# A change to a kernel

A Trainium2 kernel in raw Bass. Each change is traced through the code before it is run; then its result is given, and at the end why.

## The inputs

From the reference program:

~~~python
kernel_name = 'mk_prb_d1_jaxref_r4_4aa810'
~~~

The reference program's inputs, by name, type and shape:

~~~text
L0_attn_hidden_states: float32 [4, 1024, 512]
L0_attn_Wq: float32 [512, 2048]
L0_attn_bq: float32 [2048]
L0_attn_Wcmp: float32 [512, 1]
L0_attn_bcmp: float32 [1]
L0_attn_Wk: float32 [512, 128]
L0_attn_bk: float32 [128]
L0_attn_Wv: float32 [512, 128]
L0_attn_bv: float32 [128]
L0_attn_Wlk: float32 [512, 2048]
L0_attn_blk: float32 [2048]
L0_attn_Wlv: float32 [512, 2048]
L0_attn_blv: float32 [2048]
L0_attn_qn_w: float32 [128]
L0_attn_kn_w: float32 [128]
L0_attn_Wo: float32 [2048, 512]
L0_attn_bo: float32 [512]
L0_ffn_input2: float32 [512, 512]
L0_ffn_scale: float32 []
L0_ffn_scale1: float32 []
~~~

## The kernel

This version passes the check below. Parts that the changes do not touch are left out, as marked.

~~~python
from contextlib import ExitStack
import concourse.bass as bass
from concourse import mybir
F32 = mybir.dt.float32
F32R = mybir.dt.float32r
BF16 = mybir.dt.bfloat16
F8 = mybir.dt.float8e4
ALU = mybir.AluOpType
ACT = mybir.ActivationFunctionType
NB, SEQ, HID, NH, D = 4, 1024, 512, 16, 128
NT = SEQ // 128
KT = HID // 128
NG = NH // 2
NU = NB * NG * NT
NTT = NB * NT
NEG = -1e30
GONE = -3e38
BIG = 3.4e38
RMS_EPS = 128 * 1e-6
SQD = float(D) ** 0.5
XR, QR = 4, 2
C_ID, C_MK, C_MG, C_SEL, C_M32, C_N = 0, 128, 512, 640, 672, 704
AHEAD = 9
FIRST_TILES = 7
FIRST, LAST = -AHEAD, NU + 6
SIGNALS = (
    "tr qk v s pt c wo xt bc et kv ct ff "
    "kscale hi_qk p sq el es put_v hi_c wohi hi_x b8 ew put_et css hi_ck c8 "
    "lo_qk rs raw t1 krest add ngr mc m8 ttr mr nm lo_c acc wolo bs ba xv xn wl dg lo_x "
    "eg re wm init nb cke cm crest cadd cks lo_ck bl rsc isc wk tab rs0 "
    "r4 rstd ckp norm t2 sh split bo bo0 ones newck e8 s8 sub sqs qb qd qs qn q8 "
    "d_c d_s d_g d_3 d_t d_kv d_w0 d_w1 d_k0 d_k1 d_ko d_q0 d_q1 d_v0 d_v1 d_h d_b0 d_b1 d_xs d_i0 d_i1 d_is "
    "d_r0 d_r1 d_r2 d_r3 d_r4 d_r5 d_r6 d_r7 "
    "d_a0 d_a1 d_a2 d_a3 d_a4 d_a5 d_a6 d_a7 d_o0 d_o1 d_o2 d_o3 d_o4 d_o5 d_o6 d_o7"
).split()
def units_of(u):
    return [u] if u % 8 == 0 else [u - 1, u] if u % 2 == 0 else [u, u - 1]
def width(u):
    return 32 * (u % 8 + 1)
def nloc(u):
    return 128 if u % 8 == 0 else 256
def first_key(u):
    return 128 if u % 8 == 0 else 0
def pblocks(u):
    return ([0] if u % 8 == 0 else [0, 1]) + ([2] if u % 8 < 4 else [2, 3])
def unit_at(s, lag):
    return s - lag if 0 <= s - lag < NU else None
def tile_base(t):
    return t - AHEAD if t < 8 else 64 * (t // 8 - 1) + 9 + 7 * (t % 8)
LAGS = {"stats": (0, 0, 0), "power": (0, 0, 0), "norm": (1, 1, 1), "turn": (2, 2, 3), "hi": (2, 2, 3), "lo": (2, 2, 3),
        "max": (2, 2, 3), "ew": (3, 3, 4), "wm": (3, 3, 4), "et": (3, 4, 6), "park": (3, 3, 4)}
BLOCK_LAGS = {"kv": (4, 5, 7), "put": (4, 5, 7), "rope": (5, 5, 7), "turn": (6, 7, 9), "hi": (6, 7, 9), "lo": (6, 7, 9)}
def tile_at(s, stage):
    for t in range(NTT):
        if tile_base(t) + LAGS[stage][min(t // 4, 2)] == s:
            return t
    return None
def block_at(s, stage):
    for k in range(NTT // 4):
        if tile_base(4 * k + 3) + BLOCK_LAGS[stage][min(k, 2)] == s:
            return k
    return None
def ffn_base(t):
    return 10 + 7 * t if t < 8 else tile_base(t) + 5
FFN_ORDER = sorted(range(NTT), key=ffn_base)
def ffn_pos(t):
    return FFN_ORDER.index(t)
def ffn_at(s, lag):
    for t in range(NTT):
        if ffn_base(t) + lag == s:
            return t
    return None
def weight_chunks():
    out = [("w", 0, c, c - AHEAD) for c in range(6)]
    for s in range(64):
        gi, i = s // 8, s % 8
        if i == 4:
            out += [("o", gi, 0, s), ("o", gi, 1, s)]
        if i != 4 and i != 7 and gi + 1 < NG:
            out.append(("w", gi + 1, i if i < 4 else i - 1, s))
    return out
CHUNKS = weight_chunks()
KEPT = 16 * 2 * 6
LANDED = []
for _q, (_kind, _, _c, _) in enumerate(CHUNKS):
    LANDED.append((LANDED[_q - 2] if _q >= 2 else 0) + (2 if _kind == "w" and _c < 4 else 1))
def w_index(gi, c):
    return gi * 6 + c
def o_index(gi, c):
    return gi * 2 + c
def build(nc, x, Wq, bq, Wcmp, bcmp, Wk, bk, Wv, bv, Wlk, blk, Wlv, blv, qnw, knw, Wo, bo,
          W2, sc0, sc1, consts, tabs, ctabs, out):
    ctx = ExitStack()
    def sb(name, shape, dt=F32):
        return ctx.enter_context(nc.sbuf_tensor(name, shape, dt))
    def ps(name, shape):
        return ctx.enter_context(nc.psum_tensor(name, shape, F32))
    with ctx:
        S = {name: ctx.enter_context(nc.semaphore("s_" + name)) for name in SIGNALS}
# ... lines 100 to 121 left out
        P = sb("P", [128, 2, 2, 512])
# ... lines 123 to 132 left out
        xt = sb("xt", [128, XR, 512])
        q8 = sb("q8", [128, QR, 512], BF16)
# ... lines 135 to 139 left out
        w2q = sb("w2q", [128, KT, 512], BF16)
        et = sb("et", [128, KT, 128])
# ... lines 142 to 151 left out
        xs = nc.dram_tensor("xs", (NTT, 2, 128, 512), F32, kind="Internal").ap()
        kept = nc.dram_tensor("kept", (NG, 6, 2, 128, 512), F32, kind="Internal").ap()
        kepto = nc.dram_tensor("kepto", (NG, 2, 2, 128, 512), F32, kind="Internal").ap()
        inis = nc.dram_tensor("inis", (NTT, 128, 512), F32, kind="Internal").ap()
# ... lines 156 to 158 left out
        wm = sb("wm", [128, 32])
# ... lines 160 to 176 left out
        bT = ps("bT", [128, 512])
        bS2 = ctx.enter_context(nc.psum_tensor("bS", [128, 2, 512], F32))
        bS = [bS2[:, 0], bS2[:, 1]]
        bP = [ps("bP0", [128, 512]), ps("bP1", [128, 512])]
        bY = ps("bY", [128, 512])
        ident = cst[:, C_ID:C_ID + 128]
        def flat(ap):
            return ap.rearrange("p a b c -> p (a b c)")
        def pair(ap):
            return ap.rearrange("p a b -> p (a b)")
        def f32(ap):
            return ap.bitcast(F32)
        def rows(t):
            return acc[:, t, :] if t < 8 else ini[:, t % 2, :]
        def rows_loaded(e, t):
            if t < 8:
                e.wait_ge(S["d_a%d" % t], 16)
            else:
                e.wait_ge(S["d_i%d" % (t % 2)], 16 * ((t - 8) // 2 + 3))
        def slot8(t):
            return min(t, NT)
        def bc(ap, n):
            return ap.rearrange("(a n) -> a n", a=1).broadcast_to([128, n])
        def qk_of(w, u):
            p = 2 - u % 2
            return w[:, :, 0:p + 1:p, :]
        def logits_of(t):
            return (bY if t >= FIRST_TILES else bS[1])[:, 0:128]
        def bias_of(u, h):
            n = 2 * (u // 8 % NG) + h
            return blT[:, n:n + 1]
        def mask_of(u):
            a = C_MK + 128 * (u % 8 > 0 and u % 2 == 0)
            return cst[:, a:a + nloc(u)]
        def w_halves(gi, c):
            w = gi % 2
            if c < 4:
                return wh[:, w, c, 0:512], wl[:, w, c, 0:512]
            k0 = 2 * (c - 4)
            return wh[:, w, k0:k0 + 2, 512:768], wl[:, w, k0:k0 + 2, 512:768]
        def kept_of(g, c, n):
            return kept[g, c, n] if c < 4 else kept[g, c, n].rearrange("p (k n) -> p k n", k=2)
        def weights_there(e, gi, parts):
            if gi < NG:
                e.wait_ge(S["split"], w_index(gi, parts[-1]) + 1)
            else:
                e.wait_ge(S["d_%s%d" % ("q" if parts[0] == 0 else "v", gi % 2)], 32 * len(parts) * (gi // 2 - 3))
        def wo_there(e, gi):
            if gi < NG:
                e.wait_ge(S["wolo"], o_index(gi, 1) + 1)
            else:
                e.wait_ge(S["d_h"], 64 * (gi - NG + 1))
        def run_sync(e):
# ... lines 230 to 251 left out
            def keep(gi, c):
                e.wait_ge(S["split"], w_index(gi, c) + 1)
                for n, half in enumerate(w_halves(gi, c)):
                    e.dma_start(kept_of(gi, c, n), f32(half)).then_inc(S["d_k%d" % (gi % 2)], 16)
            def keep_wo(gi, c):
                e.wait_ge(S["wolo"], o_index(gi, c) + 1)
                e.dma_start(kepto[gi, c, 0], f32(woh[:, c, :])).then_inc(S["d_ko"], 16)
                e.dma_start(kepto[gi, c, 1], f32(wol[:, c, :])).then_inc(S["d_ko"], 16)
            def fetch_w(gi, c):
                if c == 0:
                    e.wait_ge(S["qk"], 8 * (gi - 1))
                    e.wait_ge(S["v"], 8 * (gi - 1))
                    for w in range(2):
                        e.wait_ge(S["d_k%d" % w], KEPT * NG // 2)
                landed = S["d_%s%d" % ("q" if c < 4 else "v", gi % 2)]
                for n, half in enumerate(w_halves(gi, c)):
                    e.dma_start(f32(half), kept_of(gi % NG, c, n)).then_inc(landed, 16)
            def fetch_wo(gi):
                e.wait_ge(S["wo"], 8 * gi)
                e.wait_ge(S["d_ko"], 16 * 4 * NG)
                for c in range(2):
                    e.dma_start(f32(woh[:, c, :]), kepto[gi % NG, c, 0]).then_inc(S["d_h"], 16)
                    e.dma_start(f32(wol[:, c, :]), kepto[gi % NG, c, 1]).then_inc(S["d_h"], 16)
            def load_bias(gi):
                g = gi % NG
                if gi >= 2:
                    e.wait_ge(S["raw"], 8 * (gi - 1))
                for j, w in enumerate((bq, blk)):
                    for h in range(2):
                        o = g * 256 + h * 128
                        src = w[o:o + 128].rearrange("(a d) -> a d", a=1).broadcast_to([128, 128])
                        e.dma_start(br[:, gi % 2, h, j, :], src).then_inc(S["d_b%d" % (gi % 2)], 16)
            def load_acc(t):
                i = t % 8
                if t < 8:
                    e.dma_start(acc[:, i, :], x[0, i * 128:(i + 1) * 128, :]).then_inc(S["d_a%d" % i], 16)
                    return
                e.wait_ge(S["d_is"], 16 * (t - 7))
                e.wait_ge(S["d_o%d" % i], 16 * (t // 8))
                e.dma_start(acc[:, i, :], inis[t]).then_inc(S["d_a%d" % i], 16)
            def load_w2(kt):
                if kt >= 2:
                    e.wait_ge(S["c8"], kt - 1)
                e.dma_start(ini[:, kt % 2, :], W2[kt * 128:(kt + 1) * 128, :]).then_inc(S["d_i%d" % (kt % 2)], 16)
            def load_ini(t):
                if t < 10:
                    e.wait_ge(S["c8"], KT)
                else:
                    e.wait_ge(S["d_is"], 16 * (t - 9))
                e.dma_start(ini[:, t % 2, :], x[t // 8, (t % 8) * 128:(t % 8 + 1) * 128, :]).then_inc(
                    S["d_i%d" % (t % 2)], 16)
            def park_ini(t):
                e.wait_ge(S["init"], ffn_pos(t) + 1)
                e.dma_start(inis[t], ini[:, t % 2, :]).then_inc(S["d_is"], 16)
            def park_x(t):
                e.wait_ge(S["lo_x"], t + 1)
                e.dma_start(xs[t, 0], pair(f32(xsh[:, :, :]))).then_inc(S["d_xs"], 16)
                e.dma_start(xs[t, 1], pair(f32(xsl[:, :, :]))).then_inc(S["d_xs"], 16)
            def fetch_x(t):
                u = t // 8 * 64 - 8 + t % 8
                e.wait_ge(S["qk"], u + 1)
                e.wait_ge(S["v"], u + 1)
                e.wait_ge(S["d_xs"], 32 * (t - 7))
                e.dma_start(pair(f32(xh[:, t % 8])), xs[t, 0]).then_inc(S["d_r%d" % (t % 8)], 16)
                e.dma_start(pair(f32(xl[:, t % 8])), xs[t, 1]).then_inc(S["d_r%d" % (t % 8)], 16)
            def store(u):
                b, i = u // 64, u % 8
                if b == 0:
                    e.wait_ge(S["bo0"], i + 1)
                else:
                    e.wait_ge(S["acc"], u + 1)
                e.dma_start(out[b, i * 128:(i + 1) * 128, :], acc[:, i, :]).then_inc(S["d_o%d" % i], 16)
# ... lines 324 to 350 left out
            e.dma_start(blT[:, :], blv.rearrange("(h d) -> d h", d=128),
                        allow_slow_non_contiguous=True).then_inc(S["d_3"], 16)
            qnext = 6
            for s in range(FIRST, LAST):
# ... lines 355 to 358 left out
                if tile_at(s, "park") is not None and tile_at(s, "park") >= 8:
                    park_x(tile_at(s, "park"))
                if u6 is not None and (u6 // 8) % 8 == 7 and s < NU:
                    store(u6)
                if u8 is not None and (u8 // 8) % 8 == 7 and u8 + 8 < NU:
                    load_acc(u8 // 64 * 8 + 8 + u8 % 8)
                if u2 is not None and (u2 // 8) % 8 == 7 and u2 + 8 < NU:
                    fetch_x(u2 // 64 * 8 + 8 + u2 % 8)
                while qnext < len(CHUNKS) and CHUNKS[qnext][3] <= s + 1:
                    load_chunk(qnext)
                    qnext += 1
                for kind, gi, c, split_at in CHUNKS:
                    if kind == "w" and max(split_at, 0) + 2 == s:
                        keep(gi, c)
                    if kind == "o" and split_at + 1 == s:
                        keep_wo(gi, c)
                if s >= 56 and s % 8 < 6 and s // 8 + 1 < NU // 8:
                    fetch_w(s // 8 + 1, s % 8)
                if s % 8 == 6 and 0 < s // 8 + 1 < NU // 8:
                    load_bias(s // 8 + 1)
                if 2 <= s < 2 + KT:
                    load_w2(s - 2)
                t = ffn_at(s, 5)
                if t is not None and t >= 8:
                    park_ini(t)
                t = tile_at(s + 1, "stats")
                if t is not None and t >= 8:
                    load_ini(t)
            for u in range(NU - 7, NU):
                store(u)
            for i in range(NT):
                e.wait_ge(S["d_o%d" % i], 16 * NB)
        def run_tensor(e):
            free = {"T": None, "Y": None, "V": None}
            def x_there(u):
                if u < 8:
                    e.wait_ge(S["lo_x"], u + 1)
                elif u // 8 % NG == 0:
                    e.wait_ge(S["d_r%d" % (u % 8)], 32 * (u // 64))
            def proj_qk(u, half):
                gi, i, w = u // 8, u % 8, u // 8 % 2
# ... lines 400 to 411 left out
                if half == 1:
                    last.then_inc(S["qk"], 1)
            def proj_v(u):
                gi, i, w = u // 8, u % 8, u // 8 % 2
                if free["V"]:
                    e.wait_ge(S["lo_c"], free["V"])
                if i == 0:
                    weights_there(e, gi, (4, 5))
                x_there(u)
                for kt in range(KT):
# ... lines 422 to 425 left out
                    last = e.matmul(bVC[:, 0:256], al, b, start=False, stop=kt == KT - 1)
                last.then_inc(S["v"], 1)
            def tr(u):
                e.wait_ge(S["kscale"], u + 1)
                if free["T"]:
                    e.wait_ge(S[free["T"][0]], free["T"][1])
                for k in range(4):
                    last = e.transpose(bT[:, k * 128:(k + 1) * 128], raw[:, u % 2, k // 2, k % 2, :], ident)
                last.then_inc(S["tr"], 1)
                free["T"] = ("lo_qk", u + 1)
            def scores(u, h):
                b, i, C = u // 64, u % 8, width(u)
                if h == 0:
                    e.wait_ge(S["lo_qk"], u + 1)
                    if u == 0:
                        e.wait_ge(S["eg"], FIRST_TILES)
                    if b == 0 and i % 4 == 0:
                        e.wait_ge(S["lo_ck"], i // 4 + 1)
                    if i % 4 == 0 and b:
                        e.wait_ge(S["newck"], 2 * b - 1 + i // 4)
                if u >= 1:
                    e.wait_ge(S["es"], 2 * (u - 1) + h + 1)
                a, b_ = first_key(u), 256 + C
                q_, ql_ = qkh[:, h, 0, :], qkl[:, h, 0, :]
                kh = qkh[:, h, 1:5, :].rearrange("p a c -> p (a c)")[:, a:b_]
                kl = qkl[:, h, 1:5, :].rearrange("p a c -> p (a c)")[:, a:b_]
                e.matmul(bS[h][:, a:b_], q_, kh, start=True, stop=False)
                e.matmul(bS[h][:, a:b_], q_, kl, start=False, stop=False)
                e.matmul(bS[h][:, a:b_], ql_, kh, start=False, stop=True).then_inc(S["s"], 1)
            def turn_p(u, h):
                a = 2 * u + h
                e.wait_ge(S["norm"], a + 1)
                if a >= 2:
                    e.wait_ge(S["p"], a - 1)
                for n, k in enumerate(pblocks(u)):
                    last = e.transpose(bP[h][:, n * 128:(n + 1) * 128], P[:, u % 2, h, k * 128:(k + 1) * 128], ident)
                last.then_inc(S["pt"], 1)
            def values(u, h):
                b, i = u // 64, u % 8
                ts_ = units_of(u)
                if h == 0:
                    e.wait_ge(S["p"], 2 * u + 2)
                    e.wait_ge(S["put_v"], min(u + 3, NU))
                    if u + 3 >= NU:
                        e.wait_ge(S["lo_c"], u)
                    if i % 4 == 0:
                        e.wait_ge(S["css"], 2 * b + i // 4 + 1)
                    for n in range(i // 4 + 1):
                        c = slice((len(ts_) + n) * 128, (len(ts_) + n + 1) * 128)
                        e.matmul(bVC[:, 256:512], cv[:, b % 2, n, :], pt[:, :, c], start=n == 0, stop=False)
                dst = bVC[:, 256 + h * 128:384 + h * 128]
                for n, t in enumerate(ts_):
                    last = e.matmul(dst, v_[:, t % 4, h, :], pt[:, h, n * 128:(n + 1) * 128],
                                    start=False, stop=n == len(ts_) - 1 and h == 1)
                last.then_inc(S["c"], 1)
                free["V"] = u + 1
            def out_proj(u, h):
                if h == 0:
                    e.wait_ge(S["lo_c"], u + 1)
                    e.wait_ge(S[free["Y"][0]], free["Y"][1])
                    if u % 8 == 0:
                        wo_there(e, u // 8)
# ... lines 488 to 491 left out
                if h == 1:
                    last.then_inc(S["wo"], 1)
                    free["Y"] = ("acc", u + 1)
            def turn_x(t):
                e.wait_ge(S["xn"], t + 1)
                if free["T"]:
                    e.wait_ge(S[free["T"][0]], free["T"][1])
                for kt in range(KT):
                    last = e.transpose(bT[:, kt * 128:(kt + 1) * 128], xt[:, t % XR, kt * 128:(kt + 1) * 128], ident)
                last.then_inc(S["xt"], 1)
                free["T"] = ("lo_x", t + 1)
            def logits(t):
                e.wait_ge(S["dg"], t + 1)
                if t >= FIRST_TILES:
                    e.wait_ge(S[free["Y"][0]], free["Y"][1])
                    free["Y"] = ("eg", t + 1)
                elif t:
                    e.wait_ge(S["eg"], t)
                e.matmul(logits_of(t), minus1[:, :], dg[:, :], start=True, stop=True).then_inc(S["bc"], 1)
            def entries(t):
                e.wait_ge(S["wm"], t + 1)
                if free["Y"]:
                    e.wait_ge(S[free["Y"][0]], free["Y"][1])
                for kt in range(KT):
                    last = e.matmul(bY[:, kt * 32:(kt + 1) * 32], xt[:, t % XR, kt * 128:(kt + 1) * 128], wm[:, :],
                                    start=True, stop=True)
                last.then_inc(S["et"], 1)
                free["Y"] = ("put_et", t + 1)
            def ckv(k):
                e.wait_ge(S["put_et"], 4 * k + 4)
                e.wait_ge(S[free["Y"][0]], free["Y"][1])
                if k == 0:
                    e.wait_ge(S["d_kv"], 16 * 4)
                    e.wait_ge(S["nb"], 1)
                for kt in range(KT):
                    e.matmul(bY[:, 0:256], et[:, kt, :], wkv[:, kt, :], start=kt == 0, stop=False)
                e.matmul(bY[:, 0:256], minus1[0:1, :], bkv[:, :], start=False, stop=True).then_inc(S["kv"], 1)
                free["Y"] = ("css", k + 1)
            def turn_ck(k):
                e.wait_ge(S["cks"], k + 1)
                e.wait_ge(S[free["T"][0]], free["T"][1])
                e.transpose(bT[:, 0:128], ckr[:, 0:128], ident).then_inc(S["ct"], 1)
                free["T"] = ("lo_ck", k + 1)
            def ffn(t):
                e.wait_ge(S["q8"], 4 + ffn_pos(t) + 1)
                e.wait_ge(S[free["Y"][0]], free["Y"][1])
                for kt in range(KT):
                    last = e.matmul(bY[:, :], q8[:, ffn_pos(t) % QR, kt * 128:(kt + 1) * 128], w2q[:, kt, :],
                                    start=kt == 0, stop=kt == KT - 1)
                last.then_inc(S["ff"], 1)
                free["Y"] = ("init", ffn_pos(t) + 1)
            e.wait_ge(S["d_c"], 16)
            for s in range(FIRST, 0):
                if tile_at(s, "turn") is not None:
                    turn_x(tile_at(s, "turn"))
                    logits(tile_at(s, "turn"))
                if tile_at(s, "et") is not None:
                    entries(tile_at(s, "et"))
                if block_at(s, "kv") is not None:
                    ckv(block_at(s, "kv"))
            for s in range(LAST):
                u0, u1, u2, u3, u4, u5 = (unit_at(s, lag) for lag in range(6))
                if u0 is not None:
                    proj_qk(u0, 0)
                if block_at(s, "turn") is not None:
                    turn_ck(block_at(s, "turn"))
                if tile_at(s, "turn") is not None:
                    turn_x(tile_at(s, "turn"))
                if u2 is not None:
                    scores(u2, 0)
                    scores(u2, 1)
                if block_at(s, "kv") is not None:
                    ckv(block_at(s, "kv"))
                if tile_at(s, "et") is not None:
                    entries(tile_at(s, "et"))
                if ffn_at(s, 3) is not None:
                    ffn(ffn_at(s, 3))
                if u4 is not None:
                    values(u4, 0)
                    values(u4, 1)
                if tile_at(s, "turn") is not None:
                    logits(tile_at(s, "turn"))
                if u0 is not None:
                    proj_qk(u0, 1)
                if u1 is not None:
                    tr(u1)
                if u5 is not None:
                    out_proj(u5, 0)
                    out_proj(u5, 1)
                if u3 is not None:
                    turn_p(u3, 0)
                    turn_p(u3, 1)
                if u1 is not None:
                    proj_v(u1)
        def run_scalar(e):
            def hi_qk(u):
                e.wait_ge(S["tr"], u + 1)
                if u >= 1:
                    e.wait_ge(S["s"], 2 * (u - 1) + 2)
                e.activation(qk_of(qkh, u), bT[:, :].rearrange("p (h k c) -> p h k c", h=2, k=2),
                             ACT.Copy).then_inc(S["hi_qk"], 1)
            def put_p(u, h):
                n = len(pblocks(u)) * 128
                e.wait_ge(S["pt"], 2 * u + h + 1)
                if u >= 1:
                    e.wait_ge(S["c"], 2 * (u - 1) + h + 1)
                e.activation(pt[:, h, 0:n], bP[h][:, 0:n], ACT.Copy).then_inc(S["p"], 1)
            def squares(u):
                e.wait_ge(S["raw"], u + 1)
                if u >= 1:
                    e.wait_ge(S["sqs"], u)
                e.activation(sq[:, :, 0:128], raw[:, u % 2].rearrange("p a b c -> p (a b) c"), ACT.Square).then_inc(S["sq"], 1)
            def kscale(u):
                e.wait_ge(S["r4"], u + 1)
                e.wait_ge(S["add"], u + 1)
                e.wait_ge(S["krest"], u + 1)
                for h in range(2):
                    k_ = raw[:, u % 2, h, 1, :]
                    last = e.activation(k_, k_, ACT.Copy, scale=r4[:, u % 4, 2 * h + 1:2 * h + 2])
                last.then_inc(S["kscale"], 1)
            def exp_l(u, h):
                pl = P[:, u % 2, h, 0:nloc(u)]
                e.wait_ge(S["nm"], u + 1)
                e.activation(pl, pl, ACT.Exp, scale=r4[:, u % 4, 2 * h:2 * h + 1], bias=nm[:, u % 4, h, 1:2],
                             accum_out=su[:, u % 4, h, 1:2]).then_inc(S["el"], 1)
            def exp_8(u, h):
                e.wait_ge(S["nm"], u + 1)
                if u >= 2:
                    e.wait_ge(S["mr"], 2 * (u - 2) + 2)
                    e.wait_ge(S["s8"], u - 1)
                e.activation(e8[:, u % 2, h, :], mm[:, u % 4, h, 0:8], ACT.Exp, scale=r4[:, u % 4, 2 * h:2 * h + 1],
                             bias=nm[:, u % 4, h, 0:1]).then_inc(S["e8"], 1)
            def exp_s(u, h):
                C = width(u)
                e.wait_ge(S["nm"], u + 1)
                if u >= 2:
                    e.wait_ge(S["sub"], u - 1)
                e.activation(es[:, u % 2, h, 0:C], bS[h][:, 256:256 + C], ACT.Exp,
                             scale=r4[:, u % 4, 2 * h:2 * h + 1], bias=nm[:, u % 4, h, 0:1]).then_inc(S["es"], 1)
            def put_v(u):
                e.wait_ge(S["v"], u + 1)
                if u >= 3:
                    e.wait_ge(S["c"], 2 * (u - 3) + 2)
                e.activation(pair(v_[:, u % 4]), bVC[:, 0:256], ACT.Copy).then_inc(S["put_v"], 1)
            def hi_c(u):
                e.wait_ge(S["c"], 2 * u + 2)
                if u >= 2:
                    e.wait_ge(S["wo"], u - 1)
                if u == 0:
                    e.wait_ge(S["bl"], 1)
                for h in range(2):
                    last = e.activation(ch[:, u % 2, h, :], bVC[:, 256 + h * 128:384 + h * 128], ACT.Identity,
                                        bias=bias_of(u, h))
                last.then_inc(S["hi_c"], 1)
            def hi_wo(q):
                gi, c = CHUNKS[q][1:3]
                e.wait_ge(S["d_w%d" % (q % 2)], 16 * LANDED[q])
                if gi >= 1:
                    e.wait_ge(S["wo"], 8 * gi)
                    e.wait_ge(S["d_ko"], 64 * gi)
                e.activation(woh[:, c, :], wr[:, q % 2, :], ACT.Copy).then_inc(S["wohi"], 1)
            def hi_x(t):
                e.wait_ge(S["xt"], t + 1)
                if t >= 9:
                    e.wait_ge(S["d_xs"], 32 * (t - 8))
                dst = xh[:, t] if t < 8 else xsh[:, :, :]
                e.activation(pair(dst), bT[:, :], ACT.Copy).then_inc(S["hi_x"], 1)
            def cast_x(t):
                if t >= 8:
                    e.wait_ge(S["qd"], KT + (ffn_pos(t - 1) + 1 if t > 8 else 0))
                if t == 0:
                    e.wait_ge(S["isc"], 1)
                e.activation(a8[:, slot8(t), :], bT[:, :], ACT.Copy, scale=isc[:, 0:1], saturate=False)
                e.activation(b8[:, slot8(t), :], bT[:, :], ACT.Copy, scale=isc[:, 2:3],
                             saturate=False).then_inc(S["b8"], 1)
            def cast_w2(kt):
                e.wait_ge(S["d_i%d" % (kt % 2)], 16 * (kt // 2 + 1))
                if kt:
                    e.wait_ge(S["qd"], kt)
                e.activation(a8[:, NT, :], ini[:, kt % 2, :], ACT.Copy, scale=isc[:, 1:2], saturate=False)
                e.activation(b8[:, NT, :], ini[:, kt % 2, :], ACT.Copy, scale=isc[:, 3:4], saturate=False).then_inc(S["c8"], 1)
            def diagonal(t):
                e.wait_ge(S["wl"], t + 1)
                if t == 0:
                    e.wait_ge(S["d_c"], 16)
                if t >= 1:
                    e.wait_ge(S["bc"], t)
                e.activation(dg[:, :], ident, ACT.Copy, scale=smt[:, t % 2, 2:3]).then_inc(S["dg"], 1)
            def exp_w(t):
                e.wait_ge(S["eg"], t + 1)
                if t >= 2:
                    e.wait_ge(S["wm"], t - 1)
                e.activation(eg[:, t % 2, :], eg[:, t % 2, :], ACT.Exp, scale=-1.0, bias=smt[:, t % 2, 3:4], accum_out=smt[:, t % 2, 4:5])
                e.activation(smt[:, t % 2, 5:6], smt[:, t % 2, 2:3], ACT.Exp, bias=smt[:, t % 2, 3:4]).then_inc(S["ew"], 1)
            def put_et(t):
                e.wait_ge(S["et"], t + 1)
                if t >= 4:
                    e.wait_ge(S["kv"], t // 4)
                e.activation(et[:, :, (t % 4) * 32:(t % 4 + 1) * 32], bY[:, 0:128].rearrange("p (k c) -> p k c", k=KT),
                             ACT.Copy).then_inc(S["put_et"], 1)
            def put_kv(k):
                b = k // 2
                e.wait_ge(S["kv"], k + 1)
                if k >= 1:
                    e.wait_ge(S["ct"], k)
                    e.wait_ge(S["css"], k)
                e.activation(ckr[:, :], bY[:, 0:128], ACT.Copy)
                if b >= 2:
                    e.wait_ge(S["c"], 2 * (64 * (b - 1) - 1) + 1)
                e.activation(cv[:, b % 2, k % 2, :], bY[:, 128:256], ACT.Copy)
                e.activation(junk[:, :], bY[:, 0:128], ACT.Square, accum_out=sm[:, 12:13]).then_inc(S["css"], 1)
            def hi_ck(k):
                b = k // 2
                e.wait_ge(S["ct"], k + 1)
                if b >= 2:
                    e.wait_ge(S["newck"], 2 * (b - 1))
                c = slice((k % 2) * 128, (k % 2 + 1) * 128)
                if b == 0:
                    dst = qkh[:, :, 3 + k % 2, :]
                    src = bT[:, 0:128].unsqueeze(1).broadcast_to([128, 2, 128])
                else:
                    dst, src = ckh[:, c], bT[:, 0:128]
                e.activation(dst, src, ACT.Copy).then_inc(S["hi_ck"], 1)
# ... lines 715 to 721 left out
                if tile_at(s, "ew") is not None:
                    exp_w(tile_at(s, "ew"))
# ... lines 724 to 728 left out
                if tile_at(s, "et") is not None:
                    put_et(tile_at(s, "et"))
# ... lines 731 to 734 left out
                if tile_at(s, "ew") is not None:
                    exp_w(tile_at(s, "ew"))
# ... lines 737 to 743 left out
                if tile_at(s, "et") is not None:
                    put_et(tile_at(s, "et"))
# ... lines 746 to 773 left out
        def run_vector(e):
            def put_qk(u):
                e.wait_ge(S["qk"], u + 1)
                if u % 8 == 0:
                    e.wait_ge(S["d_b%d" % (u // 8 % 2)], 64 * (u // 16 + 1))
                if u >= 2:
                    e.wait_ge(S["tr"], u - 1)
                e.tensor_tensor(flat(raw[:, u % 2]), bQK[:, :], flat(br[:, u // 8 % 2]), ALU.add).then_inc(S["raw"], 1)
            def rope_a(u):
                e.wait_ge(S["raw"], u + 1)
                if u >= 1:
                    e.wait_ge(S["add"], u)
                else:
                    e.wait_ge(S["tab"], 1)
                e.tensor_tensor(t1[:, :, :, :], raw[:, u % 2, :, :, 0:64],
                                tA[:, :, u % 8, :].unsqueeze(1).broadcast_to([128, 2, 2, 64]), ALU.mult).then_inc(S["t1"], 1)
            def sum_qk(u):
                e.wait_ge(S["sq"], u + 1)
                if u == 0:
                    e.wait_ge(S["ones"], 1)
                if u >= 4:
                    e.wait_ge(S["r4"], u - 3)
                e.tensor_reduce(ss[:, u % 4], sq[:, :, :], mybir.AxisListType.X, ALU.add).then_inc(S["sqs"], 1)
            def rope_add(u):
                e.wait_ge(S["t1"], u + 1)
                e.wait_ge(S["t2"], u + 1)
                e.tensor_tensor(raw[:, u % 2, :, :, 0:64], t1[:, :, :, :], t2[:, :, :, :],
                                ALU.add).then_inc(S["add"], 1)
            def lo_qk(u):
                e.wait_ge(S["hi_qk"], u + 1)
                e.tensor_tensor(qk_of(qkl, u), bT[:, :].rearrange("p (h k c) -> p h k c", h=2, k=2),
                                f32(qk_of(qkh, u)), ALU.subtract).then_inc(S["lo_qk"], 1)
            def neg_r(u):
                e.wait_ge(S["r4"], u + 1)
                e.tensor_scalar(ngr[:, u % 4], r4[:, u % 4, 0:4:2], -1.0, None, ALU.mult,
                                ALU.bypass).then_inc(S["ngr"], 1)
            def mask_cmp(u):
                d_ = bS2[:, :, 256 + width(u) - 32:256 + width(u)]
                e.wait_ge(S["s"], 2 * u + 2)
                e.tensor_tensor(d_, d_, cst[:, C_M32:C_M32 + 32].unsqueeze(1).broadcast_to([128, 2, 32]),
                                ALU.add).then_inc(S["mc"], 1)
            def mask_max(u, h):
                e.wait_ge(S["s"], 2 * u + h + 1)
                if u >= 2:
                    e.wait_ge(S["pt"], 2 * (u - 2) + h + 1)
                e.tensor_tensor_reduce(P[:, u % 2, h, 0:nloc(u)], bS[h][:, first_key(u):256], mask_of(u), 1.0, GONE,
                                       ALU.add, ALU.max, mm[:, u % 4, h, 8:9]).then_inc(S["ttr"], 1)
            def max8(u, h):
                e.wait_ge(S["mc"], u + 1)
                e.max(mm[:, u % 4, h, 0:8], bS[h][:, 256:256 + width(u)]).then_inc(S["m8"], 1)
            def neg_max(u):
                m = mm[:, u % 4, :, 0:9:8]
                e.wait_ge(S["m8"], 2 * u + 2)
                e.wait_ge(S["ttr"], 2 * u + 2)
                if u % 8 == 0:
                    e.wait_ge(S["ngr"], u // 8 + 1)
                    by, first, r = NEG / 10, ALU.max, ngr[:, u % 4]
                else:
                    e.wait_ge(S["r4"], u + 1)
                    by, first, r = -1.0, ALU.mult, r4[:, u % 4, 0:4:2]
                e.scalar_tensor_tensor(out=nm[:, u % 4], in0=m, scalar=by, in1=r.unsqueeze(2).broadcast_to([128, 2, 2]),
                                       op0=first, op1=ALU.mult).then_inc(S["nm"], 1)
            def strike(u, h):
                C, a = width(u), 2 * u + h
                e.wait_ge(S["e8"], a + 1)
                e.wait_ge(S["es"], a + 1)
                if u >= 1:
                    e.wait_ge(S["sub"], u)
                e.match_replace(rp[:, h, 0:C], e8[:, u % 2, h, :], es[:, u % 2, h, 0:C], 0.0).then_inc(S["mr"], 1)
            def sum_8(u):
                e.wait_ge(S["e8"], 2 * u + 2)
                if u >= 4:
                    e.wait_ge(S["rs"], u - 3)
                e.tensor_reduce(su[:, u % 4, :, 0], e8[:, u % 2], mybir.AxisListType.X, ALU.add).then_inc(S["s8"], 1)
            def sums(u):
                e.wait_ge(S["s8"], u + 1)
                e.wait_ge(S["el"], 2 * u + 2)
                e.tensor_scalar(rs[:, u % 4], su[:, u % 4], 1e-9, None, ALU.max, ALU.bypass).then_inc(S["rs0"], 1)
            def inverse(u):
                e.wait_ge(S["s8"], u + 1)
                e.wait_ge(S["el"], 2 * u + 2)
                if u % 8 == 0:
                    e.wait_ge(S["rs0"], u // 8 + 1)
                e.reciprocal(rs[:, u % 4], (su if u % 8 else rs)[:, u % 4]).then_inc(S["rs"], 1)
            def lo_c(u):
                e.wait_ge(S["hi_c"], u + 1)
                for h in range(2):
                    last = e.scalar_tensor_tensor(out=cl[:, u % 2, h, :], in0=bVC[:, 256 + h * 128:384 + h * 128],
                                                  scalar=bias_of(u, h), in1=f32(ch[:, u % 2, h, :]), op0=ALU.add,
                                                  op1=ALU.subtract)
                last.then_inc(S["lo_c"], 1)
            def add_out(u):
                a = acc[:, u % 8, :]
                e.wait_ge(S["wo"], u + 1)
                if (u // 8) % 8 != 0:
                    e.wait_ge(S["acc"], u - 7)
                elif u < 64:
                    e.wait_ge(S["xn"], u + 1)
                else:
                    e.wait_ge(S["bo"], u // 64 * 8 + u % 8 - 7)
                if u < 64 and u + 5 >= ffn_base(u % 8) + 3:
                    e.wait_ge(S["init"], ffn_pos(u % 8) + 1)
                e.tensor_tensor(a, bY[:, :], a, ALU.add).then_inc(S["acc"], 1)
            def lo_wo(q):
                gi, c = CHUNKS[q][1:3]
                e.wait_ge(S["wohi"], o_index(gi, c) + 1)
                e.tensor_tensor(wol[:, c, :], wr[:, q % 2, :], f32(woh[:, c, :]), ALU.subtract).then_inc(S["wolo"], 1)
            def norm_stats(t):
                rows_loaded(e, t)
                if t >= 2:
                    e.wait_ge(S["xn"], t - 1)
                e.bn_stats(st[:, t % 2, 0:6], rows(t)).then_inc(S["bs"], 1)
                e.wait_ge(S["bs"], t + 1)
                e.bn_aggr(st[:, t % 2, 6:8], st[:, t % 2, 0:6]).then_inc(S["ba"], 1)
                e.wait_ge(S["ba"], t + 1)
                e.tensor_scalar(st[:, t % 2, 8:9], st[:, t % 2, 7:8], 1e-5, None, ALU.add, ALU.bypass).then_inc(S["xv"], 1)
            def normalise(t):
                xs = xt[:, t % XR, :]
                e.wait_ge(S["rstd"], t + 1)
                if t >= XR:
                    e.wait_ge(S["et"], t - XR + 1)
                e.tensor_scalar(xs, rows(t), st[:, t % 2, 6:7], st[:, t % 2, 9:10], ALU.subtract, ALU.mult).then_inc(S["xn"], 1)
                e.wait_ge(S["xn"], t + 1)
                if t >= 2:
                    e.wait_ge(S["ew"], t - 1)
                e.tensor_tensor_reduce(junkd[:, :], xs, wcb[:, :], 1.0, bcm[:, 0:1], ALU.mult, ALU.add,
                                       smt[:, t % 2, 2:3]).then_inc(S["wl"], 1)
            def lo_x(t):
                hi, lo = (xh[:, t], xl[:, t]) if t < 8 else (xsh[:, :, :], xsl[:, :, :])
                e.wait_ge(S["b8"], t + 1)
                if t >= 9:
                    e.wait_ge(S["d_xs"], 32 * (t - 8))
                e.tensor_tensor(pair(lo), bT[:, :], f32(pair(hi)), ALU.subtract).then_inc(S["lo_x"], 1)
            def group_max(t):
                e.wait_ge(S["bc"], t + 1)
                if t >= 2:
                    e.wait_ge(S["ew"], t - 1)
                e.tensor_tensor_reduce(eg[:, t % 2, :], logits_of(t), cst[:, C_MG:C_MG + 128], 1.0, -GONE, ALU.add, ALU.min,
                                       smt[:, t % 2, 3:4]).then_inc(S["eg"], 1)
            def excess(n):
                if n < KT:
                    e.wait_ge(S["c8"], n + 1)
                    a, b = a8[:, NT, :], b8[:, NT, :]
                else:
                    t = FFN_ORDER[n - KT]
                    e.wait_ge(S["b8"], t + 1)
                    a, b = a8[:, slot8(t), :], b8[:, slot8(t), :]
                if n:
                    e.wait_ge(S["qs"], n)
                e.tensor_scalar(qa[:, :], a, 240.0, -240.0, ALU.min, ALU.max)
                e.tensor_scalar(qb[:, :], b, 120.0, -120.0, ALU.min, ALU.max).then_inc(S["qb"], 1)
                e.wait_ge(S["qb"], n + 1)
                e.tensor_tensor(qb[:, :], b, qb[:, :], ALU.subtract).then_inc(S["qd"], 1)
            def rejoin(n):
                dst = w2q[:, n, :] if n < KT else q8[:, (n - KT) % QR, :]
                e.wait_ge(S["qd"], n + 1)
                if n >= KT + QR:
                    e.wait_ge(S["ff"], n - KT - QR + 1)
                e.scalar_tensor_tensor(out=dst, in0=qb[:, :], scalar=2.0, in1=qa[:, :], op0=ALU.mult,
                                       op1=ALU.add).then_inc(S["qs"], 1)
            def weights4(t):
                e.wait_ge(S["ew"], t + 1)
                e.reciprocal(smt[:, t % 2, 10:11], smt[:, t % 2, 4:5]).then_inc(S["re"], 1)
                e.wait_ge(S["re"], t + 1)
                if t >= 1:
                    e.wait_ge(S["et"], t)
                e.tensor_scalar(wm[:, :], cst[:, C_SEL:C_SEL + 32], smt[:, t % 2, 10:11], smt[:, t % 2, 5:6], ALU.mult,
                                ALU.mult).then_inc(S["wm"], 1)
            def init(t, s):
                a = rows(t)
                e.wait_ge(S["ff"], ffn_pos(t) + 1)
                e.wait_ge(S["xn"], t + 1)
                if t < 8:
                    done = [u for u in range(t, 64, 8) if u < s - 5]
                    if done:
                        e.wait_ge(S["acc"], done[-1] + 1)
                e.scalar_tensor_tensor(out=a, in0=bY[:, :], scalar=isc[:, 4:5], in1=a, op0=ALU.mult,
                                       op1=ALU.add).then_inc(S["init"], 1)
            def rope_ck(k):
                e.wait_ge(S["css"], k + 1)
# ... lines 954 to 967 left out
            def lo_ck(k):
                e.wait_ge(S["hi_ck"], k + 1)
                if k < 2:
                    lo, hi = qkl[:, :, 3 + k, :], qkh[:, :, 3 + k, :]
                    src = bT[:, 0:128].unsqueeze(1).broadcast_to([128, 2, 128])
                else:
                    c = slice((k % 2) * 128, (k % 2 + 1) * 128)
                    lo, hi, src = ckl[:, c], ckh[:, c], bT[:, 0:128]
                e.tensor_tensor(lo, src, f32(hi), ALU.subtract).then_inc(S["lo_ck"], 1)
# ... lines 977 to 992 left out
                if tile_at(s, "wm") is not None:
                    weights4(tile_at(s, "wm"))
# ... lines 995 to 1001 left out
            for s in range(LAST):
# ... lines 1003 to 1035 left out
                    if u2 % 8 == 0:
                        sums(u2)
                    inverse(u2)
                if u5 is not None:
                    add_out(u5)
                if tile_at(s, "stats") is not None:
                    norm_stats(tile_at(s, "stats"))
                if tile_at(s, "norm") is not None:
                    normalise(tile_at(s, "norm"))
                if tile_at(s, "wm") is not None:
                    weights4(tile_at(s, "wm"))
                if block_at(s, "rope") is not None:
                    rope_ck(block_at(s, "rope"))
                for q, c in enumerate(CHUNKS):
                    if c[0] == "o" and c[3] == s:
                        lo_wo(q)
                if u0 is not None and u0 % 8 == 0:
                    neg_r(u0)
                if ffn_at(s, 0) is not None:
                    excess(KT + ffn_pos(ffn_at(s, 0)))
                if ffn_at(s, 1) is not None:
                    rejoin(KT + ffn_pos(ffn_at(s, 1)))
                if 5 <= s < 5 + KT:
                    excess(s - 5)
                    rejoin(s - 5)
                if s == 0:
                    e.wait_ge(S["d_3"], 32)
                    e.tensor_scalar(blT[:, :], blT[:, :], 0.5, None, ALU.mult, ALU.bypass).then_inc(S["bl"], 1)
        def run_gpsimd(e):
            def power_qk(u):
                e.wait_ge(S["sqs"], u + 1)
                if u >= 4:
                    e.wait_ge(S["es"], 2 * (u - 4) + 2)
                    e.wait_ge(S["e8"], 2 * (u - 4) + 2)
                    e.wait_ge(S["el"], 2 * (u - 4) + 2)
                e.tensor_tensor(r4[:, u % 4], ss[:, u % 4], mh[:, 0:4], ALU.pow).then_inc(S["r4"], 1)
            def power_x(t):
                e.wait_ge(S["xv"], t + 1)
                e.tensor_tensor(st[:, t % 2, 9:10], st[:, t % 2, 8:9], mh[:, 0:1], ALU.pow).then_inc(S["rstd"], 1)
            def power_ck(k):
                e.wait_ge(S["cke"], k + 1)
                e.tensor_tensor(sm[:, 14:15], sm[:, 13:14], mh[:, 0:1], ALU.pow).then_inc(S["ckp"], 1)
            def rope_rest(u):
                kr = raw[:, u % 2, :, 1, 64:128]
                e.wait_ge(S["sq"], u + 1)
                e.tensor_tensor(kr, kr, wqk[:, :].unsqueeze(1).broadcast_to([128, 2, 64]),
                                ALU.mult).then_inc(S["krest"], 1)
            def keep_8(u):
                C = width(u)
                e.wait_ge(S["mr"], 2 * u + 2)
                if u >= 2:
                    e.wait_ge(S["pt"], 2 * (u - 2) + 2)
                e.tensor_tensor(P[:, u % 2, :, 256:256 + C], es[:, u % 2, :, 0:C], rp[:, :, 0:C],
                                ALU.subtract).then_inc(S["sub"], 1)
            def normalise_p(u, h):
                C, top_ = width(u), 128 * (u % 8 // 4 + 1)
                if h == 0 and C < top_:
                    if u >= 2:
                        e.wait_ge(S["pt"], 2 * (u - 2) + 2)
                    e.memset(P[:, u % 2, :, 256 + C:256 + top_], 0.0)
                pl, pc = P[:, u % 2, h, 0:nloc(u)], P[:, u % 2, h, 256:256 + C]
                if h == 0:
                    e.wait_ge(S["rs"], u + 1)
                    e.wait_ge(S["sub"], u + 1)
                e.tensor_scalar(pl, pl, rs[:, u % 4, h, 1:2], 0.5, ALU.mult, ALU.mult)
                e.tensor_scalar(pc, pc, rs[:, u % 4, h, 0:1], 0.5, ALU.mult, ALU.mult).then_inc(S["norm"], 1)
            def rope_b(u):
                e.wait_ge(S["raw"], u + 1)
                if u >= 1:
                    e.wait_ge(S["add"], u)
                else:
                    e.wait_ge(S["tab"], 1)
                for k in range(2):
                    d_, s_ = slice(32 * k, 32 * k + 32), slice(32 - 32 * k, 64 - 32 * k)
                    last = e.tensor_tensor(t2[:, :, :, d_], raw[:, u % 2, :, :, s_],
                                           tB[:, :, u % 8, d_].unsqueeze(1).broadcast_to([128, 2, 2, 32]), ALU.mult)
                last.then_inc(S["t2"], 1)
            def split(q):
                _, gi, c, _ = CHUNKS[q]
                h_, l_ = w_halves(gi, c)
                src = wr[:, q % 2, :] if c < 4 else wr[:, q % 2, :].rearrange("p (k n) -> p k n", k=2)
                e.wait_ge(S["d_w%d" % (q % 2)], 16 * LANDED[q])
                if gi >= 2:
                    e.wait_ge(S["qk"], 8 * (gi - 1))
                    e.wait_ge(S["v"], 8 * (gi - 1))
                    e.wait_ge(S["d_k%d" % (gi % 2)], KEPT * (gi // 2))
                e.tensor_scalar(h_, src, 1.0, 1.0, ALU.mult, ALU.mult).then_inc(S["sh"], 1)
                e.wait_ge(S["sh"], w_index(gi, c) + 1)
                e.tensor_tensor(l_, src, f32(h_), ALU.subtract).then_inc(S["split"], 1)
            def add_bo(t):
                a = acc[:, t % 8, :]
                if t < 8:
                    e.wait_ge(S["acc"], 56 + t + 1)
                    e.wait_ge(S["d_3"], 32)
                else:
                    e.wait_ge(S["d_a%d" % (t % 8)], 16 * (t // 8 + 1))
                e.tensor_tensor(a, a, bob[:, :], ALU.add).then_inc(S["bo0" if t < 8 else "bo"], 1)
            def quant_nan(n):
                dst = w2q[:, n, :] if n < KT else q8[:, (n - KT) % QR, :]
                e.wait_ge(S["qs"], n + 1)
                if n:
                    e.wait_ge(S["q8"], n)
                e.tensor_scalar(qn[:, :], dst, BIG / 450.0, 0.0, ALU.mult, ALU.mult).then_inc(S["qn"], 1)
                e.wait_ge(S["qn"], n + 1)
                e.tensor_tensor(dst, dst, qn[:, :], ALU.add).then_inc(S["q8"], 1)
            def new_ck(b, n):
                e.wait_ge(S["lo_ck"], 2 * b + n + 1)
                e.wait_ge(S["s"], 2 * (64 * b - 1) + 2)
                for dst, src in ((qkh, ckh), (qkl, ckl)):
                    s_ = f32(src[:, n * 128:(n + 1) * 128]).unsqueeze(1).broadcast_to([128, 2, 128])
                    last = e.tensor_copy(dst[:, :, 3 + n, :], s_)
                last.then_inc(S["newck"], 1)
            def tables():
                b8_ = [128, NT, 64]
# ... lines 1150 to 1210 left out
        def _(e):
            run_sync(e)
        @block.tensor
        def _(e):
            run_tensor(e)
        @block.scalar
        def _(e):
            run_scalar(e)
        @block.vector
        def _(e):
            run_vector(e)
        @block.gpsimd
        def _(e):
            run_gpsimd(e)
# ... lines 1225 to 1237 left out
    def table(pos):
        ang = pos.astype(f)[:, None] * inv[None, :].astype(f)
        co, si = np.cos(ang).astype(f), np.sin(ang).astype(f)
        both = np.stack([np.concatenate([co, co], 1), np.concatenate([-si, si], 1)])
        return np.ascontiguousarray(both.reshape(2, -1, 128, 64).transpose(0, 2, 1, 3))
    return c, table(np.arange(SEQ)), table(np.arange(1, SEQ // 4 + 1) * 4 - 1)
_INS = ["hidden_states", "Wq", "bq", "Wcmp", "bcmp", "Wk", "bk", "Wv", "bv", "Wlk", "blk", "Wlv", "blv",
        "qn_w", "kn_w", "Wo", "bo"]
def kernel(**inputs):
# ... lines 1247 to 1255 left out
    for name, v in given.items():
# ... lines 1257 to 1259 left out
        args.append(nc.dram_tensor("in_" + name, a.shape, mybir.dt.from_np(a.dtype), kind="ExternalInput").ap())
    out = nc.dram_tensor("out_0", (NB, SEQ, HID), F32, kind="ExternalOutput").ap()
# ... lines 1262 to 1265 left out
~~~

## The check

Each version is built for the chip and then run in the instruction-level simulator with its race detector on. The run must end, and the outputs must be finite and agree with the reference within bounds. A version can fail by a data race, a semaphore race, a deadlock, NaN or inf, wrong values, a read of memory that it has not written, or a refusal by the build. The simulator fills memory that was never written with NaN and refuses most reads of bytes that still belong to an earlier tile.

## Change 1, to the kernel above

~~~diff
--- before.py
+++ after.py
@@ -48,7 +48,7 @@
 def tile_base(t):
     return t - AHEAD if t < 8 else 64 * (t // 8 - 1) + 9 + 7 * (t % 8)
 LAGS = {"stats": (0, 0, 0), "power": (0, 0, 0), "norm": (1, 1, 1), "turn": (2, 2, 3), "hi": (2, 2, 3), "lo": (2, 2, 3),
-        "max": (2, 2, 3), "ew": (3, 3, 4), "wm": (3, 3, 4), "et": (3, 4, 6), "park": (3, 3, 4)}
+        "max": (2, 2, 3), "ew": (3, 3, 4), "wm": (3, 3, 4), "et": (3, 4, 5), "park": (3, 3, 4)}
 BLOCK_LAGS = {"kv": (4, 5, 7), "put": (4, 5, 7), "rope": (5, 5, 7), "turn": (6, 7, 9), "hi": (6, 7, 9), "lo": (6, 7, 9)}
 def tile_at(s, stage):
     for t in range(NTT):
@@ -61,7 +61,7 @@
             return k
     return None
 def ffn_base(t):
-    return 10 + 7 * t if t < 8 else tile_base(t) + 5
+    return 10 + 7 * t if t < 8 else tile_base(t) + 9
 FFN_ORDER = sorted(range(NTT), key=ffn_base)
 def ffn_pos(t):
     return FFN_ORDER.index(t)
@@ -202,6 +202,8 @@
             return w[:, :, 0:p + 1:p, :]
         def logits_of(t):
             return (bY if t >= FIRST_TILES else bS[1])[:, 0:128]
+        def entries_of(t):
+            return (bY if t < 8 else bT)[:, 0:128]
         def bias_of(u, h):
             n = 2 * (u // 8 % NG) + h
             return blT[:, n:n + 1]
@@ -378,7 +380,7 @@
                     load_bias(s // 8 + 1)
                 if 2 <= s < 2 + KT:
                     load_w2(s - 2)
-                t = ffn_at(s, 5)
+                t = ffn_at(s, 4)
                 if t is not None and t >= 8:
                     park_ini(t)
                 t = tile_at(s + 1, "stats")
@@ -510,13 +512,28 @@
                 e.matmul(logits_of(t), minus1[:, :], dg[:, :], start=True, stop=True).then_inc(S["bc"], 1)
             def entries(t):
                 e.wait_ge(S["wm"], t + 1)
-                if free["Y"]:
-                    e.wait_ge(S[free["Y"][0]], free["Y"][1])
+                bank = "Y" if t < 8 else "T"
+                if free[bank]:
+                    e.wait_ge(S[free[bank][0]], free[bank][1])
                 for kt in range(KT):
-                    last = e.matmul(bY[:, kt * 32:(kt + 1) * 32], xt[:, t % XR, kt * 128:(kt + 1) * 128], wm[:, :],
+                    last = e.matmul(entries_of(t)[:, kt * 32:(kt + 1) * 32], xt[:, t % XR, kt * 128:(kt + 1) * 128], wm[:, :],
                                     start=True, stop=True)
                 last.then_inc(S["et"], 1)
-                free["Y"] = ("put_et", t + 1)
+                free[bank] = ("put_et", t + 1)
+            def entries_ffn(t, f):
+                e.wait_ge(S["wm"], t + 1)
+                e.wait_ge(S[free["T"][0]], free["T"][1])
+                e.wait_ge(S["q8"], 4 + ffn_pos(f) + 1)
+                e.wait_ge(S[free["Y"][0]], free["Y"][1])
+                for kt in range(KT):
+                    c = slice(kt * 128, (kt + 1) * 128)
+                    m = e.matmul(entries_of(t)[:, kt * 32:(kt + 1) * 32], xt[:, t % XR, c], wm[:, :], start=True, stop=True)
+                    if kt == KT - 1:
+                        m.then_inc(S["et"], 1)
+                    last = e.matmul(bY[:, :], q8[:, ffn_pos(f) % QR, c], w2q[:, kt, :], start=kt == 0, stop=kt == KT - 1)
+                last.then_inc(S["ff"], 1)
+                free["T"] = ("put_et", t + 1)
+                free["Y"] = ("init", ffn_pos(f) + 1)
             def ckv(k):
                 e.wait_ge(S["put_et"], 4 * k + 4)
                 e.wait_ge(S[free["Y"][0]], free["Y"][1])
@@ -562,9 +579,11 @@
                     scores(u2, 1)
                 if block_at(s, "kv") is not None:
                     ckv(block_at(s, "kv"))
-                if tile_at(s, "et") is not None:
+                if tile_at(s, "et") is not None and ffn_at(s, 3) is not None:
+                    entries_ffn(tile_at(s, "et"), ffn_at(s, 3))
+                elif tile_at(s, "et") is not None:
                     entries(tile_at(s, "et"))
-                if ffn_at(s, 3) is not None:
+                elif ffn_at(s, 3) is not None:
                     ffn(ffn_at(s, 3))
                 if u4 is not None:
                     values(u4, 0)
@@ -687,7 +706,7 @@
                 e.wait_ge(S["et"], t + 1)
                 if t >= 4:
                     e.wait_ge(S["kv"], t // 4)
-                e.activation(et[:, :, (t % 4) * 32:(t % 4 + 1) * 32], bY[:, 0:128].rearrange("p (k c) -> p k c", k=KT),
+                e.activation(et[:, :, (t % 4) * 32:(t % 4 + 1) * 32], entries_of(t).rearrange("p (k c) -> p k c", k=KT),
                              ACT.Copy).then_inc(S["put_et"], 1)
             def put_kv(k):
                 b = k // 2
@@ -1051,10 +1070,10 @@
                         lo_wo(q)
                 if u0 is not None and u0 % 8 == 0:
                     neg_r(u0)
+                if ffn_at(s, 1) is not None:
+                    rejoin(KT + ffn_pos(ffn_at(s, 1)))
                 if ffn_at(s, 0) is not None:
                     excess(KT + ffn_pos(ffn_at(s, 0)))
-                if ffn_at(s, 1) is not None:
-                    rejoin(KT + ffn_pos(ffn_at(s, 1)))
                 if 5 <= s < 5 + KT:
                     excess(s - 5)
                     rejoin(s - 5)
~~~

### Trace

1. Hunks in order.
- `LAGS["et"]`: last lag 6 → 5 (tiles t ≥ 8).
- `ffn_base` for t ≥ 8: `tile_base(t) + 5` → `+ 9`; `FFN_ORDER` and `ffn_pos` follow (semaphores qd, qs, q8, ff, init).
- `entries_of(t)`: bank bY for t < 8, bT after, columns 0:128.
- `park_ini` lag 5 → 4 (`d_is`, `inis`, `ini`).
- `entries` picks its bank; new `entries_ffn` interleaves entries in bT with the FFN in bY.
- Tensor loop: merged call, then `elif`s.
- `put_et` reads `entries_of(t)`.
- Vector: `rejoin` now precedes `excess`.

2. Schedule for t = 8..15. `tile_base` is 9, 16, 23, 30, 37, 44, 51, 58. Entries run at base+5: 14, 21, ..., 63. `ffn_base` is 18, 25, ..., 67, and ffn at lag 3 runs at 21, 28, ..., 70. So entries(t+1) meets ffn(t) at 21 through 63. Entries(8) at 14 and ffn(15) at 70 stand alone. Early ffn for t < 8 runs at 13, 20, ..., 62 and meets neither. Next batch: entries(16) at 78, ffn(16) and entries(17) at 85. Last: ffn(31) at 186+12 = 198, below `LAST` = 262. The `elif` drops no call.

3. FFN order is now 0, 1, 8, 2, 9, 3, 10, ..., 7, 14, 15, with bases 10, 17, 18, 24, 25, .... At s=18 `excess(6)` waits `qs` >= 6, which needs `rejoin(5)`, also at s=18. The old order would stop there; the new one runs rejoin first. `rejoin(5)` needs `qd` >= 6, given by excess(5) at s=17. Closed by the swap.

4. Does the q8 ring survive back-to-back positions? `rejoin(n)` waits `ff` >= n-5. Position 2 (s=19) needs ff 1 (s=13). Position 3 (s=25) needs ff 2 (s=20). Position 4 (s=26) needs ff 3 (s=21). The slot is free each time, and `qa`/`qb` are guarded by `S["qs"], n`. The step at which `quant_nan` is called is left out.

5. Slot 8 of `a8`/`b8`: `cast_x(9)` at s=19 waits `qd` >= 4 + 2 + 1 = 7, which excess(6) gives at s=18. Tile 16 casts at 76; excess for tile 15 ran at 67. The margin fell from five steps to one, but the order holds.

6. bT: can entries overwrite live data? `entries_ffn` waits `free["T"]`, normally `("lo_qk", ...)` from the preceding `tr`. lo_qk follows hi_qk, so both readers of bT are done. `scores(u2)` at the same s already waits for that lo_qk, so no new chain appears. Turn_x steps are 12, 19, 26 and entries 14, 21, 28; they never share a step. For a turned tile, `lo_x` waits `b8`, so casts finish too. Afterwards `free["T"] = ("put_et", t + 1)` makes `tr` wait for ScalarE's read.

7. Could `put_et` sit behind `hi_qk` on ScalarE? Then tr waits put_et while ScalarE waits tr. The printed loop shows `put_et` soon after `exp_w`, with many lines following; the call of `hi_qk` is left out. No cycle can be shown from printed lines.

8. PSUM bits. Entries use `start=True` on four disjoint 32-column ranges of bT, each complete in one matmul. By the Trainium skill's PSUM page, a first matmul clears only the written bank, over the quadrants it writes. The interleaved FFN accumulates in bY, another bank, so its bits survive. `et` rises on the kt=3 entry matmul and `ff` on the last FFN matmul; the skill states that matmuls start and complete in program order, so each increment covers its predecessors. bT is f32 [128, 512], so the ScalarE read of `[:, 0:128]` is legal.

9. Earlier entries: wm(8) is at s=13 and et at 14, and the tensor side waits `wm` >= t+1. `put_et(12)` at 42 needs `kv` >= 3, block 2 at 30+7 = 37. `ckv(2)` at 37 needs `put_et` 12, tile 11 at 35. `put_et(20)` at 106 needs kv 5 at 101. All hold.

10. `ini` ring: load_ini(10) runs at s=22 and waits `d_is` >= 16; park_ini(8) is at 18+4 = 22, earlier in the same loop body. Lag 5 would have put it at 23, behind the load. The new lag closes this with no slack. Park waits `init` >= 3, which follows ffn at 21. Load_ini(11) at 29 follows park(9) at 29 likewise.

11. The other reader of `d_is`: `load_acc(15)` waits 16*8 = 128. park_ini(15) is at s = 67+4 = 71, after the load_acc call within a body. load_acc(15) fires when `u8` is 63. Were u8 exactly s-8, that is s=71, and sync would wait on a park behind it with only 112 posted; were it s-9, s=72, and the park is ahead. Lines 355 to 358, which set u8, are left out.

12. Do printed lines bear on that lag? The sync tail is `for u in range(NU - 7, NU): store(u)`, and in-loop stores need `s < NU`. With u6 = s-6, s=255 would store unit 249, and the tail would store 249 again: two unordered writes of the same `out` rows. With u6 = s-7 the loop ends at 248 and the tail fits exactly. So the names here need not equal the lags, and a load lag of 9 is consistent with the store lag of 7. This is support, not proof; a lag of 8 still hangs at step 71, and again for tiles 23 (s=135) and 31 (s=199).

13. `load_ini(16)` at 72 waits 112 and needs park(14), issued at 64; ordered. `add_out`'s test uses `ffn_base(u % 8)`, unchanged for t < 8, while `ffn_pos` is recomputed consistently on both sides of `init`.

14. Weighing: bank traffic, q8 slots, quantiser order and entry timing close. The one serious exposure is the hang of load_acc(15) against park_ini(15), decided by an unprinted lag that the store tail suggests is one larger than its name. The riskiest new access is the entries write to bT, closed by `e.wait_ge(S[free["T"][0]], free["T"][1])`. A narrow pass is expected; if it fails, a deadlock at step 71 is the likely form.

Verdict before the run: it passes the check (chance of passing: 54 in 100).

### Result

The version passed the check.

## Why change 1 passed

A near version deadlocked:

~~~text
DeadlockException: Deadlock detected!
simulate(): machine quiescent with 15 timeline(s) still parked — deadlock:
  Core 0: DVE waits for ACT, ACT waits for DVE.
  Core 0: DVE is stuck at I-32248 (EventSemaphore, just before kernel.py:925): s_b8 (Sem123) is 9 and must be >= 10. ACT I-20562 (Activation, kernel.py:684) would add 1, but comes 1 instruction after I-20561, where ACT is stuck; 22 more instructions would add to it.
  Core 0: ACT is stuck at I-20561 (Activation, kernel.py:683): s_qd (Sem184) is 6 and must be >= 7. DVE I-32625 (TensorTensor, kernel.py:945) would add 1, but comes 239 instructions after I-32248, where DVE is stuck; 22 more instructions would add to it.
[cut]
~~~

From that version to this one:

~~~diff
--- before.py
+++ after.py
@@ -62,5 +62,5 @@
     return None
 def ffn_base(t):
-    return 11 + 7 * t if t < 8 else tile_base(t) + 9
+    return 10 + 7 * t if t < 8 else tile_base(t) + 9
 FFN_ORDER = sorted(range(NTT), key=ffn_base)
 def ffn_pos(t):
@@ -1071,8 +1071,8 @@
                 if u0 is not None and u0 % 8 == 0:
                     neg_r(u0)
+                if ffn_at(s, 1) is not None:
+                    rejoin(KT + ffn_pos(ffn_at(s, 1)))
                 if ffn_at(s, 0) is not None:
                     excess(KT + ffn_pos(ffn_at(s, 0)))
-                if ffn_at(s, 1) is not None:
-                    rejoin(KT + ffn_pos(ffn_at(s, 1)))
                 if 5 <= s < 5 + KT:
                     excess(s - 5)
~~~

The easiest break was the FFN schedule. `ffn_at` returns the first `t` whose `ffn_base(t) + lag` equals `s`, so two tiles with one base lose the later one. That rule comes from the code.

In the passing version `return 10 + 7 * t if t < 8 else tile_base(t) + 9` gives 10, 17, ..., 59 and 18, 25, ..., 67, all distinct. The near version's `11 + 7 * t` gives 18, ..., 60 for tiles 1 to 7, the same as tiles 8 to 14, so those seven never run `excess`, while `ffn_pos` still counts them.

The message fits. `cast_x(9)` waits `qd` for 4 + 2 + 1 = 7, but tile 8's `excess(6)` was skipped, so `s_qd` is 6. The vector engine waits in `lo_x(9)` for `b8` 10, ahead of its next `qd` increment. Of 36 increments 29 are issued; after 6, 23 remain: the one named and "22 more".

Distinct bases put tile 1 at 17 and tile 8 at 18, so `excess(6)` and `rejoin(5)` share step 18. `excess(6)` waits `qs` >= 6, which `rejoin(5)` supplies on the same queue; the printed order puts rejoin first. Base 10 with the old order would stop there by the code (not run).

On a chip. No chip run of this version is shown, and a pass in the simulator leaves that open.

The trace in hindsight. The forecast was right. Steps 3 and 5 decided it: the swap lets `excess(6)` follow `rejoin(5)`, and `cast_x(9)` needs `qd` 7 from step 18, the very wait that stuck in the near run.

Step 3 lists distinct bases, but the trace never states that `ffn_at` drops a tile on equal bases, which is the near version's fault.

Steps 11 and 12 rested on the left-out definition of `u8`: a lag of 8 would hang by the printed lines, so the pass rules it out. Step 7 rested on the left-out call of `hi_qk`; the pass shows no cycle there in the simulator. Step 4 left the step of `quant_nan` open; that ran without fault.

To carry over. When a schedule formula for two groups of tiles shifts, check that a lookup returning the first match never finds two tiles at one step, and that tiles now on adjacent steps have their producer issued before the wait on the same queue.
